# A change to a kernel

A Trainium2 kernel in Tile for eight cores. Each change is traced through the code before it is run; then its result is given, and at the end why.

## The inputs

From the reference program:

~~~python
kernel_name = 'mk_cond_seq_d2_seqx_r2_fd05ed'
~~~

The reference program's inputs, by name, type and shape, before any split over the cores:

~~~text
x: bfloat16 [2, 2048, 512]
cond_1024: bfloat16 [2, 512]
L0_cond_Wm: bfloat16 [512, 3072]
L0_cond_bm: bfloat16 [3072]
L0_cond_Lam_re: bfloat16 [128]
L0_cond_Lam_im: bfloat16 [128]
L0_cond_B_re: bfloat16 [128, 512]
L0_cond_B_im: bfloat16 [128, 512]
L0_cond_C_re: bfloat16 [512, 128]
L0_cond_C_im: bfloat16 [512, 128]
L0_cond_D_diag: bfloat16 [512]
L0_cond_log_step: bfloat16 [128]
L0_cond_Wc: bfloat16 [512, 1024]
L0_cond_bc: bfloat16 [1024]
L0_cond_W1: bfloat16 [512, 2048]
L0_cond_b1: bfloat16 [2048]
L0_cond_W2: bfloat16 [2048, 512]
L0_cond_b2: bfloat16 [512]
L1_cond_ln_g: bfloat16 [512]
L1_cond_ln_b: bfloat16 [512]
L1_cond_Wg: bfloat16 [512, 512]
L1_cond_bg: bfloat16 [512]
L1_cond_Wb: bfloat16 [512, 512]
L1_cond_bb: bfloat16 [512]
L1_cond_Wqkv: bfloat16 [1536, 512]
L1_cond_bqkv: bfloat16 [1536]
L1_cond_Wp: bfloat16 [512, 512]
L1_cond_bp: bfloat16 [512]
L1_cond_W1: bfloat16 [2048, 512]
L1_cond_b1: bfloat16 [2048]
L1_cond_W2: bfloat16 [512, 2048]
L1_cond_b2: bfloat16 [512]
~~~

## The kernel

This version passes the check below. Parts that the changes do not touch are left out, as marked.

~~~python
import contextlib
import math
import concourse.bass as bass
from concourse import mybir
from concourse.kernels.custom_comms.operand import DstId, remote_transfer
from concourse.libnrt import PhysicalAddress, get_dma_mask_from_physical, logical_to_physical_core_id
from concourse.masks import make_identity
ACT = mybir.ActivationFunctionType
ALU = mybir.AluOpType
F32 = mybir.dt.float32
BF = mybir.dt.bfloat16
ds = bass.ds
W8 = ("core_a", "core_b", "hbm")
W4 = ("core_b", "hbm")
GROUPS = [list(range(8))]
MAGIC = 12582912.0
EXP_SHIFT = -40.0
HK = 2080
def input_shard_spec():
    return {
        "x": ("core_a", W4, None),
        "L0_cond_Wm": (None, W8),
        "L0_cond_bm": (W8,),
        "L0_cond_Wc": (None, W8),
        "L0_cond_bc": (W8,),
        "L1_cond_Wg": (W4, None),
        "L1_cond_Wb": (W4, None),
        "L1_cond_bg": (W4,),
        "L1_cond_bb": (W4,),
    }
def chip_core(arm, rank):
    base = arm.logical - arm.logical % 8
    return logical_to_physical_core_id(base + rank, arm.node_id_4, trn_type="TRN2")
def dst_id(phys):
    pa = PhysicalAddress.from_phys(phys)
    return DstId(rid=pa.rid, pnc=pa.pnc)
def kernel(tc, ins, outs):
    nc = tc.nc
    V, S, G, T, SY = nc.vector, nc.scalar, nc.gpsimd, nc.tensor, nc.sync
# ... lines 40 to 42 left out
    def P(name, shape, dt=F32):
        return per.tile(shape, dt, name=name)
    ident = P("ident", [128, 128], BF)
    yy = P("yy", [128, 4, 512])
    qT = P("qT", [128, 4, 512], BF)
    kv = P("kv", [128, 2, HK], BF)
    kvr = P("kvr", [128, 2, 3, HK], BF)
    oall = P("oall", [128, 8, 512], BF)
    odram = nc.dram_tensor("odram", [3, 8, 128, 512], BF)
    WpT = P("WpT", [128, 4, 512], BF)
    Grow = P("Grow", [128, 512])
    Srow = P("Srow", [128, 512])
    Brow = P("Brow", [128, 512])
    gff = P("gff", [128, 512])
    W2 = P("W2", [128, 16, 512], BF)
    WT = P("WT", [128, 3, 4, 512], BF)
    h3 = P("h3", [128, 4, 512], BF)
    nr = P("nr", [128, 4, 512], BF)
    cols = P("cols", [128, 64])
    rws = P("rws", [128, 16])
    rwb = P("rwb", [128, 16], BF)
    rowT = P("rowT", [16, 128], BF)
    bpT = P("bpT", [4, 128], BF)
# ... lines 66 to 88 left out
    W1 = w1p.tile([128, 4, 2048], BF, name="W1")
# ... lines 90 to 96 left out
    def Q(name, shape, dt=F32):
        return sp.tile(shape, dt, name=name)
    def mmt():
        return pmm.tile([128, 512], F32, name="mm", tag="mm")
    def trt():
        return ptr.tile([128, 1024], BF, name="tr", tag="tr")
# ... lines 103 to 122 left out
    cc = glob.enter_context(tc.collective(
        replica_groups=GROUPS, shared_outs=[cg[:], gall[:], zall[:], kvr[:], oall[:], odram[:, :, :, :]], sems=13))
    man = contextlib.ExitStack()
    man.enter_context(tc.manual_schedule())
    def bcast(slot, dst, src):
        inc = cc.remote_dma_broadcast_einops(dst[:], src[:], remote_sem=cc.sems[slot], repeat="R p f -> S p R f")
        cc.wait_inc(cc.sems[slot], inc, acquire=[dst[:]])
    def vec_rows(nm):
        return ins[nm][:].rearrange("(t p) -> t p", p=128)
# ... lines 132 to 135 left out
        G.dma_start(out=rowsL[i:i + 1, :], in_=vec_rows(nm))
    make_identity(nc, ident[:])
    G.iota(ioa[:, 0:512], pattern=[[1, 512]], base=0, channel_multiplier=0, allow_small_or_imprecise_dtypes=True)
    def ld_x(t):
        SY.dma_start(out=x_sb[:, t, :], in_=ins["x"][0, 128 * t:128 * t + 128, :])
# ... lines 141 to 156 left out
    for i, (v_, m_) in enumerate(((1.0, 1.0), (512.0, 1.0), (1024.0, 513.0), (1536.0, 1025.0))):
# ... lines 158 to 161 left out
    def ln_stats(src):
        st = wk.tile([128, 6], F32, name="st", tag="st")
        mv = wk.tile([128, 2], F32, name="mv", tag="mv")
        V.bn_stats(st[:], src)
        V.bn_aggr(mv[:], st[:])
        V.tensor_scalar(mv[:, 1:2], mv[:, 1:2], 1e-5, None, op0=ALU.add)
        return mv
    def ln_rstd(mv):
        rs = wk.tile([128, 1], F32, name="rs", tag="rs")
        G.tensor_tensor(rs[:], mv[:, 1:2], mhalf[:], op=ALU.pow)
        return rs
    def ln_norm(dst, src, mv, rs):
        V.tensor_scalar(dst, src, mv[:, 0:1], rs, op0=ALU.subtract, op1=ALU.mult)
    def ln_apply(src, dst):
        mv = ln_stats(src)
        ln_norm(dst, src, mv, ln_rstd(mv)[:])
    def evac_scaled(dst, src, scale, shift, on_act):
        if on_act and shift is None:
            S.activation(dst, src, ACT.Copy, scale=scale)
        elif on_act:
            S.activation(dst, src, ACT.Identity, scale=scale, bias=shift)
        elif shift is None:
            V.tensor_scalar(dst, src, scale, None, op0=ALU.mult)
        else:
            V.tensor_scalar(dst, src, scale, shift, op0=ALU.mult, op1=ALU.add)
    def ln_norm_act(dst, src, mv, rs):
        nm = wk.tile([128, 1], F32, name="nm", tag="nm")
        G.tensor_scalar(nm[:], mv[:, 0:1], rs, -1.0, op0=ALU.mult, op1=ALU.mult)
        S.activation(dst, src, ACT.Identity, scale=rs, bias=nm[:])
    def ln_stats2(s0, s1):
        st = [wk.tile([128, 6], F32, name="st", tag="st") for _ in range(2)]
        mv = wk.tile([128, 2, 2], F32, name="mv2", tag="mv2")
        V.bn_stats(st[0][:], s0)
        V.bn_stats(st[1][:], s1)
        for i in range(2):
            V.bn_aggr(mv[:, i, :], st[i][:])
        V.tensor_scalar(mv[:, :, 1], mv[:, :, 1], 1e-5, None, op0=ALU.add)
        return mv
    def ln_rstd2(mv):
        rs = wk.tile([128, 2], F32, name="rs2", tag="rs2")
        G.tensor_tensor(rs[:], mv[:, :, 1], mhalf[:].to_broadcast([128, 2]), op=ALU.pow)
        return [(mv[:, i, :], rs[:, i:i + 1]) for i in range(2)]
    def half_T_mm(hf, tiles):
        for t in range(2):
            for d in range(4):
                T.transpose(tiles[d // 2][:, 256 * (d % 2) + 128 * t:256 * (d % 2) + 128 * t + 128],
                            nr[:, 2 * hf + t, 128 * d:128 * d + 128], ident[:])
    def half_T(hf, tiles, dst, scale, shift, act=(0, 1)):
        half_T_mm(hf, tiles)
        for d in (0, 2, 1, 3):
            evac_scaled(dst[:, d, 256 * hf:256 * hf + 256], tiles[d // 2][:, 256 * (d % 2):256 * (d % 2) + 256], scale[:, d:d + 1],
                        None if shift is None else shift[:, d:d + 1], act[d // 2])
    def warm(n):
        wt = mmt()
        for _ in range(n):
            T.matmul(wt[:], ident[:], wsrc, start=True, stop=True)
    colC = Q("colC", [128, 4])
    colL = Q("colL", [128, 3])
# ... lines 220 to 230 left out
    BT = Q("BT", [128, 2, 4, 128], BF)
    zz = Q("zz", [128, 2, 512], BF)
    th = zz[:].rearrange("p a b -> p (a b)").bitcast(F32)
    pm = mmt()
    tTv = tT[:].rearrange("p (b t) -> p t b", b=2)
    def cond_mm(j):
        for t in range(4):
            w = Wm[:, t, 128 * j:128 * j + 128] if j < 3 else Wc[:, t, :]
            T.matmul(pm[:, 2 * j:2 * j + 2], w, tTv[:, t, :], start=(t == 0), stop=(t == 3), skip_group_check=True)
    pa = trt()
    T.transpose(pa[:, 0:8], rowsC[:], ident[0:8, 0:8])
    V.tensor_copy(tT[:], pa[:, 0:8])
    st1 = [wk.tile([128, 6], F32, name="st", tag="st") for _ in range(4)]
    mv1 = [wk.tile([128, 2, 2], F32, name="mv2", tag="mv2") for _ in range(2)]
    def ln1_aggr(k):
        for i in range(2):
            V.bn_aggr(mv1[k][:, i, :], st1[2 * k + i][:])
        V.tensor_scalar(mv1[k][:, :, 1], mv1[k][:, :, 1], 1e-5, None, op0=ALU.add)
    V.bn_stats(st1[0][:], x_sb[:, 0, :])
    pM = trt()
    T.transpose(pM[:, 0:4], rowsM[:], ident[0:4, 0:4])
    for j in range(4):
        cond_mm(j)
    pL = mmt()[:].bitcast(BF)
    T.transpose(pL[:, 0:3], rowsL[:], ident[0:3, 0:3])
    V.tensor_copy(colC[:], pM[:, 0:4])
    V.tensor_tensor(cgs[:].rearrange("p (j b) -> p j b", b=2), pm[:, 0:8].rearrange("p (j b) -> p j b", b=2),
                    colC[:].unsqueeze(2).to_broadcast([128, 4, 2]), op=ALU.add)
    bcast(0, cg, cgs)
    G.memset(Cc[:, :, :, 0:1], 0.0)
    G.memset(rowsB[:, 0:1], 0.0)
    for i, nm in enumerate(("L0_cond_C_re", "L0_cond_C_im")):
        SY.dma_start(out=Cc[:, i, :, :], in_=ins[nm][:, :].rearrange("(t p) c -> p t c", p=128))
    offB = {}
# ... lines 265 to 275 left out
    for i in range(2):
        V.bn_aggr(mv1[0][:, i, :], st1[i][:])
    V.tensor_scalar(sm[:, 4:5], tu, MAGIC, MAGIC, op0=ALU.add, op1=ALU.subtract)
    V.tensor_scalar(mv1[0][:, :, 1], mv1[0][:, :, 1], 1e-5, None, op0=ALU.add)
    V.tensor_tensor(tu, tu, sm[:, 4:5], op=ALU.subtract)
    V.tensor_tensor(a_, lre, dt_, op=ALU.mult)
    n01 = ln_rstd2(mv1[0])
# ... lines 283 to 293 left out
    def ln1_T(t):
        for d in range(4):
            T.transpose(pu_t[d // 2][:, 512 * (d % 2) + 128 * t:512 * (d % 2) + 128 * t + 128], nr[:, t, 128 * d:128 * d + 128], ident[:])
    V.tensor_scalar(ph[:, 0:512], th, MAGIC, MAGIC, op0=ALU.add, op1=ALU.subtract)
    V.tensor_tensor(ph[:, 0:512], th, ph[:, 0:512], op=ALU.subtract)
    ln_norm_act(nr[:, 3, :], x_sb[:, 3, :], *n23[1])
    ln_norm(nr[:, 2, :], x_sb[:, 2, :], *n23[0])
# ... lines 301 to 303 left out
    G.tensor_scalar(phs[:], phv[:], MAGIC, None, op0=ALU.add)
    G.tensor_scalar(phs[:], phs[:], MAGIC, None, op0=ALU.subtract)
    G.tensor_tensor(ph[:, 512:516], phv[:], phs[:], op=ALU.subtract)
    warm(6)
    pB = mmt()[:].bitcast(BF)
    for i, Bm in enumerate((Bre, Bim)):
        for d in range(4):
            T.transpose(pB[:, 512 * i + 128 * d:512 * i + 128 * d + 128], Bm[:, 128 * d:128 * d + 128], ident[:])
    ln1_T(0)
    ln1_T(1)
# ... lines 314 to 318 left out
    nc.scalar.preload_act_table_set("trig_and_small")
    pb = mmt()[:].bitcast(BF)
    T.transpose(pb[:, 0:nB], rowsB[0:nB, :], ident[0:nB, 0:nB])
    warm(2)
    def bcol(nm, n):
        return colB[:, offB[nm]:offB[nm] + n]
# ... lines 325 to 345 left out
    for i in range(2):
        pu = mmt()
        for d in range(4):
            T.matmul(pu[:], BT[:, i, d, :], uT[:, d, :], start=(d == 0), stop=(d == 3))
# ... lines 350 to 353 left out
    for d in range(4):
        V.tensor_scalar(Gdg[:, d, :], ident[:], mflat[:, 8 + d:9 + d], None, op0=ALU.mult)
    V.tensor_tensor(Dg, bcol("L0_cond_D_diag", 4), mflat[:, 8:12], op=ALU.mult)
    for d in range(4):
        V.tensor_scalar(Ddg[:, d, :], ident[:], Dg[:, d:d + 1], None, op0=ALU.mult)
    pC = [mmt(), mmt()]
    for i in range(2):
        for d in range(4):
            T.matmul(pC[i][:, 128 * d:128 * d + 128], Cc[:, i, d, :], Gdg[:, d, :], start=True, stop=True, skip_group_check=True)
    nr_, ni_, den = sm[:, 8:9], sm[:, 9:10], sm[:, 5:6]
    c2r, c2i, c2in, c2rn = sm[:, 16:17], sm[:, 17:18], sm[:, 18:19], sm[:, 19:20]
# ... lines 365 to 375 left out
    G.tensor_tensor(sm[:, 15:16], ni_, lre, op=ALU.mult)
    G.tensor_tensor(sm[:, 15:16], sm[:, 14:15], sm[:, 15:16], op=ALU.subtract)
    G.tensor_tensor(c2r, sm[:, 13:14], sm[:, 11:12], op=ALU.mult)
    G.tensor_tensor(c2in, sm[:, 15:16], sm[:, 11:12], op=ALU.mult)
# ... lines 380 to 395 left out
    for j in range(3):
        n = 3 - j
        st0 = (1 + j) * 4
        for Tb, mu in ((TabA, muA), (TabB, muB)):
            G.tensor_copy(Tb[:, st0:st0 + 5 * (n - 1) + 1:5, :], mu[:, 1 + j:2 + j, :].to_broadcast([128, n, 2]))
    Cg = Q("Cg", [128, 2, 512], BF)
    G.tensor_tensor(Cg[:, 0, :], Ctm[:, 0, :], Ctm[:, 1, :], op=ALU.add)
    def tmp(k):
        return tw.tile([128, 512], BF, name="tmp" + k, tag="tmp" + k)
    vv = Q("vv", [128, 2, 512], BF)
    zend = Q("zend", [128, 2])
    rb = rr.to_broadcast([128, 512])
    tA, tB, tC, tD = tmp("a"), tmp("b"), tmp("a"), tmp("b")
    V.tensor_tensor(tA[:], Ub[:, 0, :], cosT, op=ALU.mult)
# ... lines 410 to 412 left out
    V.tensor_tensor(vv[:, 0, :], tA[:], tB[:], op=ALU.add)
    V.tensor_tensor(vv[:, 1, :], tD[:], tC[:], op=ALU.subtract)
    for i in range(2):
        V.tensor_tensor_scan(zz[:, i, :], rb, vv[:, i, :], 0.0, op0=ALU.mult, op1=ALU.add)
# ... lines 417 to 425 left out
    G.tensor_tensor(Aff, Aff, t1, op=ALU.mult)
    G.tensor_tensor(Bff, ccol[:, 4:8], t1, op=ALU.mult)
    G.tensor_tensor(Bff, Bff, mflat[:, 12:16], op=ALU.add)
    G.tensor_copy(ones[:], ident[0:16, 0:16].unsqueeze(2).to_broadcast([16, 16, 128]))
    xs = Q("xs", [128, 2, 512], BF)
    tA, tB, tC, tD = tmp("a"), tmp("b"), tmp("a"), tmp("b")
    V.tensor_tensor(tA[:], zz[:, 0, :], cosT, op=ALU.mult)
    V.tensor_tensor(tB[:], zz[:, 1, :], sinT, op=ALU.mult)
    V.tensor_tensor(Cg[:, 1, :], Ctm[:, 2, :], Ctm[:, 3, :], op=ALU.add)
    V.tensor_tensor(xs[:, 0, :], tA[:], tB[:], op=ALU.subtract)
    V.tensor_tensor(tC[:], zz[:, 0, :], sinT, op=ALU.mult)
    V.tensor_tensor(tD[:], zz[:, 1, :], cosT, op=ALU.mult)
    V.tensor_tensor(xs[:, 1, :], tC[:], tD[:], op=ALU.add)
    WTv = WT[:].rearrange("p c d n -> p (c d n)")
    WpTv = WpT[:].rearrange("p d n -> p (d n)")
    def wtrans(k, pw):
        for m in range(8):
            idx = 8 * k + m
            c, d, g = idx // 16, (idx // 4) % 4, idx % 4
            T.transpose(pw[:, 128 * m:128 * m + 128], Wq[:, c, g, 128 * d:128 * d + 128], ident[:])
    def wptrans(k, pw):
        for m in range(8):
            idx = 8 * k + m
            d, o = idx // 4, idx % 4
            T.transpose(pw[:, 128 * m:128 * m + 128], Wp[:, o, 128 * d:128 * d + 128], ident[:])
    def wt_out(k, pw):
        if k < 6:
            S.activation(WTv[:, 1024 * k:1024 * k + 1024], pw, ACT.Copy)
        else:
            S.activation(WpTv[:, 1024 * (k - 6):1024 * (k - 6) + 1024], pw, ACT.Copy, scale=1.0 / math.sqrt(512.0))
    def wt_do(k, pw):
        (wtrans if k < 6 else wptrans)(k % 6, pw)
        wt_out(k, pw)
    pys = [mmt() for _ in range(4)]
    for t in range(4):
        tt = slice(128 * t, 128 * t + 128)
        T.matmul(pys[t][:], ident[:], x_sb[:, t, :], start=True, stop=False, skip_group_check=True)
        for d in range(4):
            T.matmul(pys[t][:, 128 * d:128 * d + 128], uT[:, d, tt], Ddg[:, d, :], start=False, stop=False, skip_group_check=True)
    for k in (2, 3):
        wt_do(k, trt()[:])
    for k in (0, 1):
        wt_do(k, mmt()[:].bitcast(BF))
    for k in (4, 5):
        wt_do(k, trt()[:])
    for i in range(2):
        for t in range(4):
            T.matmul(pys[t][:], xs[:, i, 128 * t:128 * t + 128], Cg[:, i, :], start=False, stop=False, skip_group_check=True)
        wt_do(6 + i, mmt()[:].bitcast(BF))
    warm_to = trt()[:].bitcast(F32)
    for _ in range(3):
        T.matmul(warm_to, ident[:], wsrc, start=True, stop=True)
    nc.scalar.preload_act_table_set("gelu_apprx_tanh_and_others")
    Xi = Q("Xi", [128, 3])
    jk = Q("jk", [128, 8])
    zo = zall[:, ds(vb_i * 4, 4), :]
    for i, Tb in enumerate((TabA, TabB)):
        V.scalar_tensor_tensor(jk[:].rearrange("p (s t) -> p s t", t=2), Tb[:, ds(vc_i * 4, 4), :], 1.0, zo, op0=ALU.mult, op1=ALU.mult, accum_out=Xi[:, i:i + 1])
    V.tensor_scalar(Xi[:, 2:3], Xi[:, 1:2], -1.0, None, op0=ALU.mult)
    CX = Q("CX", [128, 2, 512], BF)
# ... lines 486 to 494 left out
    for t in range(4):
        SY.dma_start(out=W1[:, :, 512 * t:512 * t + 512], in_=ins["L0_cond_W1"][:, 512 * t:512 * t + 512].rearrange("(d p) c -> p d c", p=128))
        if t == 1:
            SY.dma_start(out=Wg[:], in_=ins["L1_cond_Wg"][:, :])
            SY.dma_start(out=Wb[:], in_=ins["L1_cond_Wb"][:, :])
            SY.dma_start(out=cbc[:], in_=ins["cond_1024"][:, :].partition_broadcast(128))
            SY.dma_start(out=b2row[:], in_=ins["L0_cond_b2"][:].unsqueeze(0))
            SY.dma_start(out=bqkv[:], in_=ins["L1_cond_bqkv"][:].rearrange("(g p c) -> p g c", p=128, c=3))
    for t in range(4):
        SY.dma_start(out=W2[:, 4 * t:4 * t + 4, :], in_=ins["L0_cond_W2"][512 * t:512 * t + 512, :].rearrange("(t p) c -> p t c", p=128))
    for t in range(4):
        for i, Tx in enumerate((Tre, Tim)):
            T.matmul(pys[t][:], Tx[:, 128 * t:128 * t + 128], CX[:, i, :], start=False, stop=(i == 1), skip_group_check=True)
    warm(8)
    nT = hTn = None
    hp_pool = []
    def ln2(hf):
        t0, t1_ = 2 * hf, 2 * hf + 1
        m0 = ln_stats(pys[t0][:])
        r0_ = ln_rstd(m0)
        m1 = ln_stats(pys[t1_][:])
        r1_ = ln_rstd(m1)
        ln_norm_act(nr[:, t0, :], pys[t0][:], m0, r0_[:])
        ln_norm(nr[:, t1_, :], pys[t1_][:], m1, r1_[:])
    nT = x_sb
    ln2(0)
    half_T(0, (trt(), trt()), nT, Aff, Bff)
    for t in range(2):
        S.activation(yy[:, t, :], pys[t][:], ACT.Copy)
    ln2(1)
    gb = Q("gb", [128, 2])
    junk = tmp("a")
    ownc = cbc[:, ds(vb_i, 1), :].rearrange("p o n -> p (o n)")
    V.scalar_tensor_tensor(junk[:], Wg[:], 1.0, ownc, op0=ALU.mult, op1=ALU.mult, accum_out=gb[:, 0:1])
    V.scalar_tensor_tensor(junk[:], Wb[:], 1.0, ownc, op0=ALU.mult, op1=ALU.mult, accum_out=gb[:, 1:2])
    V.tensor_tensor(gb[:], gb[:], colB[:, 0:2], op=ALU.add)
    bcast(2, gall, gb)
    V.tensor_copy(bqc[:], bqkv[:])
    def bc_row(dst, base, rt_):
        pr = mmt()
        for d in range(4):
            T.matmul(pr[:, 128 * d:128 * d + 128], ones[0:rt_.shape[0], base + d, :], rt_[:], start=True, stop=True, skip_group_check=True)
        V.tensor_copy(dst[:], pr[:])
    def rows_a():
        V.tensor_copy(gam[:], gall[:, ds(vb_i * 4, 4), :])
        gcol, btcol = gam[:, :, 0], gam[:, :, 1]
        V.tensor_tensor(rws[:, 4:8], gcol, bcol("L1_cond_ln_g", 4), op=ALU.mult)
        V.tensor_tensor(t1, gcol, bcol("L1_cond_ln_b", 4), op=ALU.mult)
        V.tensor_tensor(rws[:, 8:12], t1, btcol, op=ALU.add)
        V.tensor_copy(rws[:, 0:4], mflat[:, 20:24])
        V.memset(rws[:, 12:16], 0.0)
        V.tensor_copy(rwb[:], rws[:])
        V.tensor_copy(shb[:], rws[:, 8:12])
        prow = mmt()[:].bitcast(BF)
        T.transpose(prow[0:16, 0:128], rwb[:], ident[:])
        V.tensor_copy(rowT[:], prow[0:16, 0:128])
    def rows_b1():
        psb = mmt()
        for i, c in enumerate((0, 2)):
            for g in range(4):
                for d in range(4):
                    T.matmul(psb[:, 4 * i + g:4 * i + g + 1], WT[:, c, d, 128 * g:128 * g + 128], shb[:, d:d + 1], start=(d == 0), stop=(d == 3), skip_group_check=True)
        V.tensor_tensor(qb[:], psb[:, 0:4], bqc[:, :, 0], op=ALU.add)
        V.tensor_tensor(vbc[:], psb[:, 4:8], bqc[:, :, 2], op=ALU.add)
    def rows_b2():
        psb2 = mmt()
        for o in range(4):
            for d in range(4):
                T.matmul(psb2[:, o:o + 1], WpT[:, d, 128 * o:128 * o + 128], vbc[:, d:d + 1], start=(d == 0), stop=(d == 3), skip_group_check=True)
        V.tensor_tensor(bpc[:], psb2[:, 0:4], bcol("L1_cond_bp", 4), op=ALU.add)
    def rows_c1():
        pbt = mmt()[:].bitcast(BF)
        T.transpose(pbt[0:4, 0:128], bpc[:], ident[:])
        V.tensor_copy(bpT[:], pbt[0:4, 0:128])
    def rows_c2():
        bc_row(Brow, 0, bpT)
        bc_row(Grow, 4, rowT)
        bc_row(Srow, 8, rowT)
    hT = h1p.tile([128, 16, 256], BF, name="hT")
    b1c = bcol("L0_cond_b1", 16)
    def ffn1(hf, f2s):
        cc_ = slice(256 * hf, 256 * hf + 256)
        for f2 in f2s:
            pf = mmt()
            for k in range(2):
                f = 2 * f2 + k
                for d in range(4):
                    T.matmul(pf[:, 256 * k:256 * k + 256], W1[:, d, 128 * f:128 * f + 128], nT[:, d, cc_], start=(d == 0), stop=(d == 3), skip_group_check=True)
            for k in range(2):
                f = 2 * f2 + k
                S.activation(hT[:, f, :], pf[:, 256 * k:256 * k + 256], ACT.Gelu_apprx_tanh, bias=b1c[:, f:f + 1])
    def ffn2_mm(pf, t, fs):
        if 0 in fs:
            T.matmul(pf[:], one1[:], b2row[:], start=True, stop=False, skip_group_check=True)
        for f in fs:
            T.matmul(pf[:], hT[:, f, 128 * (t % 2):128 * (t % 2) + 128], W2[:, f, :], start=False, stop=(f == 15), skip_group_check=True)
    def ffn2_out(pf, t):
        z = wz.tile([128, 512], F32, name="z", tag="z")
        V.tensor_tensor(z[:], pf[:], gff[:], op=ALU.mult)
        V.tensor_tensor(yy[:, t, :], yy[:, t, :], z[:], op=ALU.add)
        ln_apply(yy[:, t, :], nr[:, t, :])
    def kv_k(hf, pt, g2):
        for gg_ in range(2):
            for d in range(4):
                T.matmul(pt[:, 256 * gg_:256 * gg_ + 256], WT[:, 1, d, 128 * (2 * g2 + gg_):128 * (2 * g2 + gg_) + 128],
                         h3[:, d, 256 * hf:256 * hf + 256], start=(d == 0), stop=(d == 3), skip_group_check=True)
        V.tensor_copy(kv[:, hf, 512 * g2:512 * g2 + 512], pt[:])
    def kv_q(hf, pt, g2):
        for gg_ in range(2):
            g = 2 * g2 + gg_
            for d in range(4):
                T.matmul(pt[:, 256 * gg_:256 * gg_ + 256], WT[:, 0, d, 128 * g:128 * g + 128],
                         h3[:, d, 256 * hf:256 * hf + 256], start=(d == 0), stop=(d == 3), skip_group_check=True)
        for gg_ in range(2):
            g = 2 * g2 + gg_
            V.tensor_scalar(qT[:, g, 256 * hf:256 * hf + 256], pt[:, 256 * gg_:256 * gg_ + 256], qb[:, g:g + 1], None, op0=ALU.add)
    def kv_v(hf, pt, t2):
        t = 2 * hf + t2
        for d in range(4):
            T.matmul(pt[:], h3[:, d, 128 * t:128 * t + 128], WT[:, 2, d, :], start=(d == 0), stop=(d == 3))
        V.tensor_copy(kv[:, hf, 1024 + 528 * t2:1024 + 528 * t2 + 528].rearrange("p (h e) -> p h e", e=33)[:, :, 0:32],
                      pt[:].rearrange("p (h e) -> p h e", e=32))
    for hf in range(2):
        for t2 in range(2):
            G.memset(kv[:, hf, 1024 + 528 * t2:1024 + 528 * t2 + 528].rearrange("p (h e) -> p h e", e=33)[:, :, 32:33], 1.0)
    ffn1(0, range(2))
    half_T(1, (trt(), trt()), nT, Aff, Bff, (0, 0))
    for t in range(2, 4):
        S.activation(yy[:, t, :], pys[t][:], ACT.Copy)
    ffn1(0, range(2, 8))
    pf = mmt()
    ffn2_mm(pf, 0, range(8))
    rows_a()
    ffn2_mm(pf, 0, range(8, 16))
    bc_row(gff, 0, rowT)
    ffn2_out(pf, 0)
    pf = mmt()
    ffn2_mm(pf, 1, range(16))
    ffn2_out(pf, 1)
    ffn1(1, range(2))
    rows_b1()
    ffn1(1, range(2, 4))
    rows_b2()
    half_T(0, (trt(), trt()), h3, rws[:, 4:8], None, (0, 0))
    ffn1(1, range(4, 6))
    for g2 in range(2):
        kv_k(0, mmt(), g2)
    ffn1(1, range(6, 8))
    nc.scalar.preload_act_table_set("exp_and_others")
    for g2 in range(2):
        kv_q(0, mmt(), g2)
    rows_c1()
    for t2 in range(2):
        kv_v(0, mmt(), t2)
    rows_c2()
    man.close()
    s5s.close()
    ps.close()
    ats = contextlib.ExitStack()
    at = ats.enter_context(tc.sbuf_pool(name="att", bufs=1))
    ptp = ats.enter_context(tc.sbuf_pool(name="pt", bufs=7))
    fp = ats.enter_context(tc.sbuf_pool(name="fin", bufs=2))
    scp = ats.enter_context(tc.psum_pool(name="sc", bufs=2))
    acp = ats.enter_context(tc.psum_pool(name="acc", bufs=1))
    msp = ats.enter_context(tc.psum_pool(name="msc", bufs=1))
    part = at.tile([128, 4, 4, 132], F32, name="part")
    oTs = at.tile([128, 4, 512], BF, name="oTs")
    def misc():
        return msp.tile([128, 512], F32, name="ms", tag="ms")
    def send_kv(slot, hf, a, b):
        for arm in tc.SwitchCoreId([mybir.EngineType.Pool], n=512):
            r = arm.logical % 8
            peers = [chip_core(arm, r // 4 * 4 + (r % 4 - j) % 4) for j in (1, 2, 3)]
            for pd in peers:
                assert get_dma_mask_from_physical(arm.pa.phys, pd) == 0xFFFF
            cc.remote_dma_fused([remote_transfer(
                dst_ids=[dst_id(pd) for pd in peers], dma_engine_mask=0xFFFF, remote_sem=cc.sems[slot].sem,
                src=kv[:, hf, a:b], dsts=[kvr[:, hf, j, a:b] for j in range(3)])])
        cc.wait_inc(cc.sems[slot], 48, acquire=[kvr[:, hf, j, a:b] for j in range(3)])
    def send_out(slot, qt, ob):
        for arm in tc.SwitchCoreId([mybir.EngineType.Pool], n=512):
            r = arm.logical % 8
            root = chip_core(arm, 0)
            cc.remote_dma_fused([remote_transfer(
                dst_ids=[dst_id(root)], dma_engine_mask=get_dma_mask_from_physical(arm.pa.phys, root),
                remote_sem=cc.sems[slot].sem, src=ob[:], dst=oall[:, r, :] if qt == 3 else odram[qt, r, :, :])])
            if r == 0:
                tot = sum(get_dma_mask_from_physical(chip_core(arm, q), root).bit_count() for q in range(8))
                cc.wait_inc(cc.sems[slot], tot, acquire=[oall[:]] if qt == 3 else [odram[qt, :, :, :]])
        for arm in tc.SwitchCoreId([mybir.EngineType.SP], n=512):
            if arm.logical % 8 == 0:
                if qt == 3:
                    SY.dma_start(out=out.rearrange("b (c q p) d -> q p (b c) d", c=4, q=4)[qt, :, :, :], in_=oall[:])
                else:
                    SY.dma_start(out=out.rearrange("b (c q p) d -> q (b c) p d", c=4, q=4)[qt, :, :, :], in_=odram[qt, :, :, :])
    send_kv(3, 0, 0, 1024)
    send_kv(4, 0, 1024, HK)
    def ksrc(hf, s, g, h4, kt):
        base = kv[:, hf, :] if s < 0 else kvr[:, hf, s, :]
        return base[32 * h4:32 * h4 + 32, 256 * g + 128 * kt:256 * g + 128 * kt + 128]
    def vsrc(hf, s, h, kt):
        base = kv[:, hf, :] if s < 0 else kvr[:, hf, s, :]
        return base[:, 1024 + 528 * kt + 33 * h:1024 + 528 * kt + 33 * h + 33]
    tasks = []
    def visit(q0, nq, hf, g, srcs, have, done):
        vis = {"q0": q0, "nq": nq, "g": g, "have": have, "done": done, "open": False}
        items = [(vis, 4 * g + h4, hf, s) for s in srcs for h4 in range(4)]
        items[-1][0]["last"] = len(tasks) + len(items) - 1
        tasks.extend(items)
    for g in range(4):
        visit(0, 2, 0, g, [(-1,)], False, False)
    for g in range(4):
        visit(0, 2, 0, g, [(0,), (1,), (2,)], True, False)
    nB_units = len(tasks) // 3
    for g in range(4):
        visit(2, 2, 0, g, [(-1,), (0,), (1,), (2,)], False, False)
    for g in range(4):
        visit(0, 2, 1, g, [(-1,), (0,), (1,), (2,)], True, True)
    for qt in (2, 3):
        for g in range(4):
            visit(qt, 1, 1, g, [(-1, 0), (1, 2)], True, True)
    units = [list(range(i, min(i + 3, len(tasks)))) for i in range(0, len(tasks), 3)]
    def blocks(tk):
        vis, h, hf, s = tk
        return [(src, kt) for src in s for kt in range(2)]
    def emit_S(u):
        st = scp.tile([128, 1536], F32, name="sT", tag="sT")
        todo = []
        for i, n in enumerate(u):
            vis, h, hf, s = tasks[n]
            w = 128 * vis["nq"]
            for j, (src, kt) in enumerate(blocks(tasks[n])):
                todo.append((j, i, h, hf, src, kt, vis["q0"], w))
        todo.sort(key=lambda z: (z[0], z[1]))
        for j, i, h, hf, src, kt, q0, w in todo:
            g, h4 = h // 4, h % 4
            T.matmul(st[:, 512 * i + w * j:512 * i + w * j + w], ksrc(hf, src, g, h4, kt),
                     qT[32 * h4:32 * h4 + 32, g, 128 * q0:128 * q0 + w], start=True, stop=True, tile_position=(32 * h4, 0))
        p = ptp.tile([128, 1536], BF, name="p", tag="p")
        n_ = 512 * len(u)
        S.activation(p[:, 0:n_], st[:, 0:n_], ACT.Exp, bias=nb[:])
        return p
    def finish_group(qt, g):
        ov = part[:, qt, g, :].rearrange("p (h e) -> p h e", e=33)
        rl = fp.tile([128, 4], F32, name="rl", tag="rl")
        V.reciprocal(rl[:], ov[:, :, 32])
        on = fp.tile([128, 128], BF, name="on", tag="on")
        V.tensor_tensor(on[:].rearrange("p (h e) -> p h e", e=32), ov[:, :, 0:32], rl[:].unsqueeze(2).to_broadcast([128, 4, 32]), op=ALU.mult)
        pt_ = misc()[:].bitcast(BF)
        T.transpose(pt_[:, 0:128], on[:], ident[:])
        V.tensor_copy(oTs[:, qt, 128 * g:128 * g + 128], pt_[:, 0:128])
        if g == 3:
            finish_rows(qt)
    def finish_rows(qt):
        pw = misc()
        for d in range(4):
            T.matmul(pw[:], oTs[:, qt, 128 * d:128 * d + 128], WpT[:, d, :], start=(d == 0), stop=(d == 3))
        h1 = fp.tile([128, 512], F32, name="h1", tag="h1")
        V.tensor_tensor(h1[:], pw[:], yy[:, qt, :], op=ALU.add)
        n_ = fp.tile([128, 512], F32, name="n_", tag="n_")
        ln_apply(h1[:], n_[:])
        G.tensor_tensor(h1[:], h1[:], Srow[:], op=ALU.add)
        V.tensor_tensor(n_[:], n_[:], Grow[:], op=ALU.mult)
        ob = fp.tile([128, 512], BF, name="ob", tag="ob")
        V.tensor_tensor(ob[:], n_[:], h1[:], op=ALU.add)
        send_out(7 + qt, qt, ob)
    cur = {}
    def emit_PV(u, p):
        for i, n in enumerate(u):
            tk = tasks[n]
            vis, h, hf, s = tk
            w = 128 * vis["nq"]
            h4 = h % 4
            if not vis["open"]:
                cur["acc"] = acp.tile([128, 264], F32, name="ac", tag="ac")
            acc = cur["acc"]
            for j, (src, kt) in enumerate(blocks(tk)):
                for q in range(vis["nq"]):
                    T.matmul(acc[:, 132 * q + 33 * h4:132 * q + 33 * h4 + 33], p[:, 512 * i + w * j + 128 * q:512 * i + w * j + 128 * q + 128],
                             vsrc(hf, src, h, kt), start=not vis["open"], stop=True, skip_group_check=True)
                    vis["open"] = True
            if n == vis["last"]:
                q0, nq, g = vis["q0"], vis["nq"], vis["g"]
                dst = part[:, q0:q0 + nq, g, :]
                src_ = acc[:, 0:132 * nq].rearrange("p (q e) -> p q e", q=nq)
                if vis["have"]:
                    V.tensor_tensor(dst, src_, dst, op=ALU.add)
                else:
                    V.tensor_copy(dst, src_)
                if vis["done"]:
                    for q in range(q0, q0 + nq):
                        finish_group(q, g)
    for t in range(2):
        G.tensor_tensor(yy[:, t, :], yy[:, t, :], Brow[:], op=ALU.add)
    side = []
    hold = {}
    def add_ffn2(t):
        def first():
            hold["pf"] = misc()
            ffn2_mm(hold["pf"], t, range(0, 4))
        side.append(first)
        for k in (1, 2):
            side.append(lambda k=k: ffn2_mm(hold["pf"], t, range(4 * k, 4 * k + 4)))
        def last():
            ffn2_mm(hold["pf"], t, range(12, 16))
            ffn2_out(hold["pf"], t)
            G.tensor_tensor(yy[:, t, :], yy[:, t, :], Brow[:], op=ALU.add)
        side.append(last)
    add_ffn2(2)
    add_ffn2(3)
    side.append(lambda: half_T(1, (lambda m_: (m_[:, 0:512], m_[:, 512:1024]))(misc()[:].bitcast(BF)), h3, rws[:, 4:8], None, (0, 0)))
    for g2 in range(2):
        side.append(lambda g2=g2: kv_k(1, misc(), g2))
    side.append(lambda: send_kv(5, 1, 0, 1024))
    for g2 in range(2):
        side.append(lambda g2=g2: kv_q(1, misc(), g2))
    for t2 in range(2):
        side.append(lambda t2=t2: kv_v(1, misc(), t2))
    side.append(lambda: send_kv(6, 1, 1024, HK))
    prev = None
    for k, u in enumerate(units):
        p = emit_S(u)
        if prev:
            emit_PV(*prev)
        prev = (u, p)
        if side:
            side.pop(0)()
    emit_PV(*prev)
    glob.close()
    ats.close()
    ffs.close()
    top.close()
~~~

## The check

Each version is built for the chip and then run in the instruction-level simulator with its race detector on. The run must end, and the outputs must be finite and agree with the reference within bounds. A version can fail by a data race, a semaphore race, a deadlock, NaN or inf, wrong values, a read of memory that it has not written, or a refusal by the build. The simulator fills memory that was never written with NaN and refuses most reads of bytes that still belong to an earlier tile. Tile gives a tile its slot at its first write; tiles of one tag take their slots in the order in which the code first writes them, while other ready work may be reordered; a deadlock over slots is found when the kernel is built.

## Change 1, to the kernel above

~~~diff
--- before.py
+++ after.py
@@ -530,8 +530,8 @@
     V.tensor_tensor(gb[:], gb[:], colB[:, 0:2], op=ALU.add)
     bcast(2, gall, gb)
     V.tensor_copy(bqc[:], bqkv[:])
-    def bc_row(dst, base, rt_):
-        pr = mmt()
+    def bc_row(dst, base, rt_, new=None):
+        pr = (new or mmt)()
         for d in range(4):
             T.matmul(pr[:, 128 * d:128 * d + 128], ones[0:rt_.shape[0], base + d, :], rt_[:], start=True, stop=True, skip_group_check=True)
         V.tensor_copy(dst[:], pr[:])
@@ -563,13 +563,19 @@
                 T.matmul(psb2[:, o:o + 1], WpT[:, d, 128 * o:128 * o + 128], vbc[:, d:d + 1], start=(d == 0), stop=(d == 3), skip_group_check=True)
         V.tensor_tensor(bpc[:], psb2[:, 0:4], bcol("L1_cond_bp", 4), op=ALU.add)
     def rows_c1():
-        pbt = mmt()[:].bitcast(BF)
+        pbt = misc()[:].bitcast(BF)
         T.transpose(pbt[0:4, 0:128], bpc[:], ident[:])
         V.tensor_copy(bpT[:], pbt[0:4, 0:128])
-    def rows_c2():
-        bc_row(Brow, 0, bpT)
-        bc_row(Grow, 4, rowT)
-        bc_row(Srow, 8, rowT)
+    def send_kv(slot, hf, a, b):
+        for arm in tc.SwitchCoreId([mybir.EngineType.Pool], n=512):
+            r = arm.logical % 8
+            peers = [chip_core(arm, r // 4 * 4 + (r % 4 - j) % 4) for j in (1, 2, 3)]
+            for pd in peers:
+                assert get_dma_mask_from_physical(arm.pa.phys, pd) == 0xFFFF
+            cc.remote_dma_fused([remote_transfer(
+                dst_ids=[dst_id(pd) for pd in peers], dma_engine_mask=0xFFFF, remote_sem=cc.sems[slot].sem,
+                src=kv[:, hf, a:b], dsts=[kvr[:, hf, j, a:b] for j in range(3)])])
+        cc.wait_inc(cc.sems[slot], 48, acquire=[kvr[:, hf, j, a:b] for j in range(3)])
     hT = h1p.tile([128, 16, 256], BF, name="hT")
     b1c = bcol("L0_cond_b1", 16)
     def ffn1(hf, f2s):
@@ -593,25 +599,23 @@
         V.tensor_tensor(z[:], pf[:], gff[:], op=ALU.mult)
         V.tensor_tensor(yy[:, t, :], yy[:, t, :], z[:], op=ALU.add)
         ln_apply(yy[:, t, :], nr[:, t, :])
-    def kv_k(hf, pt, g2):
-        for gg_ in range(2):
-            for d in range(4):
-                T.matmul(pt[:, 256 * gg_:256 * gg_ + 256], WT[:, 1, d, 128 * (2 * g2 + gg_):128 * (2 * g2 + gg_) + 128],
-                         h3[:, d, 256 * hf:256 * hf + 256], start=(d == 0), stop=(d == 3), skip_group_check=True)
-        V.tensor_copy(kv[:, hf, 512 * g2:512 * g2 + 512], pt[:])
-    def kv_q(hf, pt, g2):
-        for gg_ in range(2):
+    def kq_mm(c, hf, pt, g2, gs=(0, 1)):
+        for gg_ in gs:
             g = 2 * g2 + gg_
             for d in range(4):
-                T.matmul(pt[:, 256 * gg_:256 * gg_ + 256], WT[:, 0, d, 128 * g:128 * g + 128],
+                T.matmul(pt[:, 256 * gg_:256 * gg_ + 256], WT[:, c, d, 128 * g:128 * g + 128],
                          h3[:, d, 256 * hf:256 * hf + 256], start=(d == 0), stop=(d == 3), skip_group_check=True)
+    def k_out(hf, pt, g2):
+        V.tensor_copy(kv[:, hf, 512 * g2:512 * g2 + 512], pt[:])
+    def q_out(hf, pt, g2):
         for gg_ in range(2):
             g = 2 * g2 + gg_
             V.tensor_scalar(qT[:, g, 256 * hf:256 * hf + 256], pt[:, 256 * gg_:256 * gg_ + 256], qb[:, g:g + 1], None, op0=ALU.add)
-    def kv_v(hf, pt, t2):
+    def v_mm(hf, pt, t2, dd=range(4)):
         t = 2 * hf + t2
-        for d in range(4):
-            T.matmul(pt[:], h3[:, d, 128 * t:128 * t + 128], WT[:, 2, d, :], start=(d == 0), stop=(d == 3))
+        for d in dd:
+            T.matmul(pt[:], h3[:, d, 128 * t:128 * t + 128], WT[:, 2, d, :], start=(d == 0), stop=(d == 3), skip_group_check=True)
+    def v_out(hf, pt, t2):
         V.tensor_copy(kv[:, hf, 1024 + 528 * t2:1024 + 528 * t2 + 528].rearrange("p (h e) -> p h e", e=33)[:, :, 0:32],
                       pt[:].rearrange("p (h e) -> p h e", e=32))
     for hf in range(2):
@@ -638,15 +642,16 @@
     half_T(0, (trt(), trt()), h3, rws[:, 4:8], None, (0, 0))
     ffn1(1, range(4, 6))
     for g2 in range(2):
-        kv_k(0, mmt(), g2)
+        pt = mmt()
+        kq_mm(1, 0, pt, g2)
+        k_out(0, pt, g2)
+    send_kv(3, 0, 0, 1024)
     ffn1(1, range(6, 8))
     nc.scalar.preload_act_table_set("exp_and_others")
     for g2 in range(2):
-        kv_q(0, mmt(), g2)
-    rows_c1()
-    for t2 in range(2):
-        kv_v(0, mmt(), t2)
-    rows_c2()
+        pt = mmt()
+        kq_mm(0, 0, pt, g2)
+        q_out(0, pt, g2)
     man.close()
     s5s.close()
     ps.close()
@@ -661,16 +666,6 @@
     oTs = at.tile([128, 4, 512], BF, name="oTs")
     def misc():
         return msp.tile([128, 512], F32, name="ms", tag="ms")
-    def send_kv(slot, hf, a, b):
-        for arm in tc.SwitchCoreId([mybir.EngineType.Pool], n=512):
-            r = arm.logical % 8
-            peers = [chip_core(arm, r // 4 * 4 + (r % 4 - j) % 4) for j in (1, 2, 3)]
-            for pd in peers:
-                assert get_dma_mask_from_physical(arm.pa.phys, pd) == 0xFFFF
-            cc.remote_dma_fused([remote_transfer(
-                dst_ids=[dst_id(pd) for pd in peers], dma_engine_mask=0xFFFF, remote_sem=cc.sems[slot].sem,
-                src=kv[:, hf, a:b], dsts=[kvr[:, hf, j, a:b] for j in range(3)])])
-        cc.wait_inc(cc.sems[slot], 48, acquire=[kvr[:, hf, j, a:b] for j in range(3)])
     def send_out(slot, qt, ob):
         for arm in tc.SwitchCoreId([mybir.EngineType.Pool], n=512):
             r = arm.logical % 8
@@ -687,8 +682,9 @@
                     SY.dma_start(out=out.rearrange("b (c q p) d -> q p (b c) d", c=4, q=4)[qt, :, :, :], in_=oall[:])
                 else:
                     SY.dma_start(out=out.rearrange("b (c q p) d -> q (b c) p d", c=4, q=4)[qt, :, :, :], in_=odram[qt, :, :, :])
-    send_kv(3, 0, 0, 1024)
-    send_kv(4, 0, 1024, HK)
+    man2 = contextlib.ExitStack()
+    man2.enter_context(tc.manual_schedule(engines={
+        mybir.EngineType.PE, mybir.EngineType.Activation, mybir.EngineType.DVE, mybir.EngineType.Pool}))
     def ksrc(hf, s, g, h4, kt):
         base = kv[:, hf, :] if s < 0 else kvr[:, hf, s, :]
         return base[32 * h4:32 * h4 + 32, 256 * g + 128 * kt:256 * g + 128 * kt + 128]
@@ -734,39 +730,65 @@
         n_ = 512 * len(u)
         S.activation(p[:, 0:n_], st[:, 0:n_], ACT.Exp, bias=nb[:])
         return p
-    def finish_group(qt, g):
-        ov = part[:, qt, g, :].rearrange("p (h e) -> p h e", e=33)
-        rl = fp.tile([128, 4], F32, name="rl", tag="rl")
-        V.reciprocal(rl[:], ov[:, :, 32])
-        on = fp.tile([128, 128], BF, name="on", tag="on")
-        V.tensor_tensor(on[:].rearrange("p (h e) -> p h e", e=32), ov[:, :, 0:32], rl[:].unsqueeze(2).to_broadcast([128, 4, 32]), op=ALU.mult)
-        pt_ = misc()[:].bitcast(BF)
-        T.transpose(pt_[:, 0:128], on[:], ident[:])
-        V.tensor_copy(oTs[:, qt, 128 * g:128 * g + 128], pt_[:, 0:128])
+    defer = []
+    def later(k, fn):
+        defer.append((k, fn))
+    def finish(k, q0, nq, g):
+        qs = range(q0, q0 + nq)
+        final = q0 == 3
+        on = fp.tile([128, 2, 128], BF, name="on", tag="on")
+        for i, qt in enumerate(qs):
+            ov = part[:, qt, g, :].rearrange("p (h e) -> p h e", e=33)
+            rl = fp.tile([128, 4], F32, name="rl", tag="rl")
+            V.reciprocal(rl[:], ov[:, :, 32])
+            V.tensor_tensor(on[:, i, :].rearrange("p (h e) -> p h e", e=32), ov[:, :, 0:32], rl[:].unsqueeze(2).to_broadcast([128, 4, 32]), op=ALU.mult)
+        def turn():
+            if final and g == 3:
+                pt_ = scp.tile([128, 1536], F32, name="sT", tag="sT")[:].bitcast(BF)
+            else:
+                pt_ = misc()[:].bitcast(BF)
+            for i in range(nq):
+                T.transpose(pt_[:, 128 * i:128 * i + 128], on[:, i, :], ident[:])
+            V.tensor_copy(oTs[:, q0:q0 + nq, 128 * g:128 * g + 128], pt_[:, 0:128 * nq].rearrange("p (q e) -> p q e", q=nq))
+        later(k + 1, turn)
+        if final and g == 2:
+            later(k + 2, lambda: wp_mm(3, range(3)))
         if g == 3:
-            finish_rows(qt)
-    def finish_rows(qt):
-        pw = misc()
-        for d in range(4):
-            T.matmul(pw[:], oTs[:, qt, 128 * d:128 * d + 128], WpT[:, d, :], start=(d == 0), stop=(d == 3))
+            if final:
+                later(k + 1, lambda: wp_mm(3, range(3, 4)))
+                later(k + 1, lambda: rows(3))
+            else:
+                for i, qt in enumerate(qs):
+                    later(k + 2 + 3 * i, lambda qt=qt: wp_mm(qt, range(2)))
+                    later(k + 3 + 3 * i, lambda qt=qt: wp_mm(qt, range(2, 4)))
+                    later(k + 3 + 3 * i, lambda qt=qt: rows(qt))
+    def wp_mm(qt, ds_):
+        if 0 in ds_:
+            hold["pw"] = misc()
+        for d in ds_:
+            T.matmul(hold["pw"][:], oTs[:, qt, 128 * d:128 * d + 128], WpT[:, d, :], start=(d == 0), stop=(d == 3), skip_group_check=True)
+    def rows(qt):
         h1 = fp.tile([128, 512], F32, name="h1", tag="h1")
-        V.tensor_tensor(h1[:], pw[:], yy[:, qt, :], op=ALU.add)
-        n_ = fp.tile([128, 512], F32, name="n_", tag="n_")
-        ln_apply(h1[:], n_[:])
-        G.tensor_tensor(h1[:], h1[:], Srow[:], op=ALU.add)
-        V.tensor_tensor(n_[:], n_[:], Grow[:], op=ALU.mult)
+        V.tensor_tensor(h1[:], hold["pw"][:], yy[:, qt, :], op=ALU.add)
+        hs = fp.tile([128, 512], F32, name="hs", tag="hs")
+        G.tensor_tensor(hs[:], h1[:], Srow[:], op=ALU.add)
+        mv = ln_stats(h1[:])
+        rs = ln_rstd(mv)
+        hm = fp.tile([128, 512], F32, name="hm", tag="hm")
+        V.scalar_tensor_tensor(hm[:], h1[:], mv[:, 0:1], Grow[:], op0=ALU.subtract, op1=ALU.mult)
         ob = fp.tile([128, 512], BF, name="ob", tag="ob")
-        V.tensor_tensor(ob[:], n_[:], h1[:], op=ALU.add)
+        V.scalar_tensor_tensor(ob[:], hm[:], rs[:], hs[:], op0=ALU.mult, op1=ALU.add)
         send_out(7 + qt, qt, ob)
     cur = {}
-    def emit_PV(u, p):
+    hold = {}
+    def emit_PV(k, u, p):
         for i, n in enumerate(u):
             tk = tasks[n]
             vis, h, hf, s = tk
             w = 128 * vis["nq"]
             h4 = h % 4
             if not vis["open"]:
-                cur["acc"] = acp.tile([128, 264], F32, name="ac", tag="ac")
+                cur["acc"] = acp.tile([128, 512], F32, name="ac", tag="ac")
             acc = cur["acc"]
             for j, (src, kt) in enumerate(blocks(tk)):
                 for q in range(vis["nq"]):
@@ -782,44 +804,82 @@
                 else:
                     V.tensor_copy(dst, src_)
                 if vis["done"]:
-                    for q in range(q0, q0 + nq):
-                        finish_group(q, g)
-    for t in range(2):
-        G.tensor_tensor(yy[:, t, :], yy[:, t, :], Brow[:], op=ALU.add)
+                    finish(k, q0, nq, g)
     side = []
-    hold = {}
+    def va(t2):
+        pt = misc() if t2 == 0 else acp.tile([128, 512], F32, name="ac", tag="ac")
+        v_mm(0, pt, t2)
+        v_out(0, pt, t2)
+    def first_v():
+        va(0)
+        va(1)
+        send_kv(4, 0, 1024, HK)
+    side += [None, first_v]
     def add_ffn2(t):
-        def first():
-            hold["pf"] = misc()
-            ffn2_mm(hold["pf"], t, range(0, 4))
-        side.append(first)
-        for k in (1, 2):
-            side.append(lambda k=k: ffn2_mm(hold["pf"], t, range(4 * k, 4 * k + 4)))
-        def last():
-            ffn2_mm(hold["pf"], t, range(12, 16))
-            ffn2_out(hold["pf"], t)
+        cuts = [0, 2, 5, 7, 10, 13, 16]
+        def piece(i):
+            if i == 0:
+                hold["pf"] = misc()
+            ffn2_mm(hold["pf"], t, range(cuts[i], cuts[i + 1]))
+            if i == 5:
+                ffn2_out(hold["pf"], t)
+        side.extend([lambda i=i: piece(i) for i in range(6)])
+    add_ffn2(2)
+    side.append(None)
+    add_ffn2(3)
+    side.append(rows_c1)
+    side.append(lambda: bc_row(Brow, 0, bpT, misc))
+    def turn_b():
+        m_ = misc()[:].bitcast(BF)
+        half_T(1, (m_[:, 0:512], m_[:, 512:1024]), h3, rws[:, 4:8], None, (0, 0))
+    side.append(lambda: bc_row(Grow, 4, rowT, misc))
+    side.append(turn_b)
+    def add_kq(c, out_fn):
+        for g2 in range(2):
+            def piece(g2, i):
+                if i == 0:
+                    hold["kq"] = misc()
+                kq_mm(c, 1, hold["kq"], g2, (i,))
+                if i == 1:
+                    out_fn(1, hold["kq"], g2)
+            side.extend([lambda g2=g2, i=i: piece(g2, i) for i in range(2)])
+    side.append(None)
+    add_kq(0, q_out)
+    def add_brow():
+        for t in range(4):
             G.tensor_tensor(yy[:, t, :], yy[:, t, :], Brow[:], op=ALU.add)
-        side.append(last)
-    add_ffn2(2)
-    add_ffn2(3)
-    side.append(lambda: half_T(1, (lambda m_: (m_[:, 0:512], m_[:, 512:1024]))(misc()[:].bitcast(BF)), h3, rws[:, 4:8], None, (0, 0)))
-    for g2 in range(2):
-        side.append(lambda g2=g2: kv_k(1, misc(), g2))
+    add_kq(1, k_out)
     side.append(lambda: send_kv(5, 1, 0, 1024))
-    for g2 in range(2):
-        side.append(lambda g2=g2: kv_q(1, misc(), g2))
     for t2 in range(2):
-        side.append(lambda t2=t2: kv_v(1, misc(), t2))
+        def vpiece(t2, i):
+            if i == 0:
+                hold["v"] = misc()
+            v_mm(1, hold["v"], t2, range(2 * i, 2 * i + 2))
+            if i == 1:
+                v_out(1, hold["v"], t2)
+        side.extend([lambda t2=t2, i=i: vpiece(t2, i) for i in range(2)])
     side.append(lambda: send_kv(6, 1, 1024, HK))
-    prev = None
-    for k, u in enumerate(units):
-        p = emit_S(u)
-        if prev:
-            emit_PV(*prev)
-        prev = (u, p)
+    side.append(add_brow)
+    side.append(lambda: bc_row(Srow, 8, rowT, misc))
+    ps_ = {}
+    nU = len(units)
+    for k in range(nU + 2):
+        if k < nU:
+            ps_[k] = emit_S(units[k])
+        if k >= 2:
+            emit_PV(k, units[k - 2], ps_.pop(k - 2))
+        due = [f for kk, f in defer if kk <= k]
+        defer[:] = [(kk, f) for kk, f in defer if kk > k]
+        for f in due:
+            f()
         if side:
-            side.pop(0)()
-    emit_PV(*prev)
+            f = side.pop(0)
+            if f:
+                f()
+    while defer:
+        defer.sort(key=lambda z: z[0])
+        defer.pop(0)[1]()
+    man2.close()
     glob.close()
     ats.close()
     ffs.close()
~~~

### Trace

1. The hunks, in order.
 - `bc_row` takes an optional tile maker `new`.
 - `rows_c1` moves from `mmt` to `misc`; `rows_c2` goes; `send_kv` moves up unchanged.
 - `kv_k`, `kv_q`, `kv_v` split into `kq_mm`, `v_mm` and `k_out`, `q_out`, `v_out`.
 - The half-0 tail: K, then `send_kv(3, ...)`, then Q. V, `rows_c1` and the rows leave the first manual section.
 - `man2` fixes the order on PE, Activation, DVE and Pool through the attention part.
 - `finish_group` and `finish_rows` become `finish`, `wp_mm`, `rows` with a `defer` list; tags `on`, `hs`, `hm`, `ms`, `sT`.
 - `emit_PV` takes `k`; tag `ac` grows to 512 columns.
 - `side` is rebuilt, and PV runs two units behind S.

2. PSUM space. `sc` has 2 tiles of 1536 fp32, 3 banks each, so 6 banks. `acc` at 512 fp32 is 1 bank and `msc` 1 bank. The sum is 8 of 8, as the skill page on PSUM counts banks. The growth of `ac` from 264 to 512 columns stays inside its bank.

3. The task numbering, since every schedule question depends on it.
 - First visits: 4 x 1 x 4 = 16 tasks, 0 to 15.
 - Second: 4 x 3 x 4 = 48, tasks 16 to 63.
 - Third, `visit(2, 2, 0, g, ...)`: 4 x 16 = 64, tasks 64 to 127.
 - Fourth, `visit(0, 2, 1, ...)`: tasks 128 to 191.
 - `qt` 2 is 192 to 223 and `qt` 3 is 224 to 255.
 - Units of 3 give 86 units; unit u starts at task 3u. Unit 21 holds 63, 64, 65.

4. The `side` numbering, one pop per trip k, after `emit_S` and `emit_PV` of that trip.
 - 0 `None`, 1 `first_v`.
 - `cuts` has 7 entries, so 6 pieces: `add_ffn2(2)` is 2 to 7.
 - 8 `None`; `add_ffn2(3)` is 9 to 14.
 - 15 `rows_c1`, 16 Brow, 17 Grow, 18 `turn_b`, 19 `None`.
 - `add_kq(0, q_out)`: 20 and 21 for `g2` 0, 22 and 23 for `g2` 1.
 - `add_kq(1, k_out)`: 24 to 27; 28 `send_kv(5, ...)`.
 - V pieces 29 to 32; 33 `send_kv(6, ...)`; 34 `add_brow`; 35 Srow.

5. Can the single `ms` slot lock up, with a held tile still to be written while another is first written on the ordered PE queue? Among the side pieces each holder finishes before the next opens: `va(0)` at 1, `pf` 2 to 7, then 9 to 14, then one tile each at 15 to 18, `kq` pairs from 20 to 27, `v` pairs 29 to 32, Srow at 35. The first `done` visit ends at task 143, unit 47, so `finish` runs at k=49, after the side list has ended at 35. Deferred users: for `q0` 0, g=3 ends at task 191, unit 63, k=65: `turn` 66, `wp_mm(0)` 67 and 68, `wp_mm(1)` 70 and 71. For `qt` 2, `turn` falls at 69, 72, 74 and 77, then `wp_mm` at 78 and 79. For `qt` 3, `turn` is at 80, 82, 85; `wp_mm(3, range(3))` opens at 86 and stays open, and the last `turn` at 88 takes an `sT` tile instead. No trip interleaves two `ms` holders, so no slot cycle appears here.

6. The `ac` slot: `va(1)` opens and evacuates it at k=1, and PV first opens it at k=2. Half-0 V is written at k=1 by `v_out`, ahead of the first `vsrc` read at k=2. Remote V is sent there too on slot 4, with `wait_inc(..., 48, acquire=...)` before the reads of `kvr`. That order holds.

7. Half 1 of K and V: task 128 sits in unit 42, so `emit_S` reads `kv[:, 1]` at k=42, after `k_out` at 25 and 27 and the wait of slot 5 at 28. PV of unit 42 runs at k=44, after 32 and 33. Closed by those indices.

8. Half 1 of Q. `emit_S` reads `qT[32 * h4:32 * h4 + 32, g, 128 * q0:128 * q0 + w]`. Tasks 64 and 65 have `q0` 2, `nq` 2, g=0, so they read columns 256 to 511 of `qT[:, 0]`, partitions 0 to 63. Is that half written before trip 21?
 - `q_out(0, pt, g2)` in the first section writes only columns 0 to 255.
 - Columns 256 to 511 come from `q_out(1, hold["kq"], 0)`, called in `piece(0, 1)`, entry 21.
 - Trip 20: `emit_S(units[20])` covers tasks 60 to 62 (`q0` 0, written); the side entry is `piece(0, 0)`, matmuls only.
 - Trip 21: `ps_[k] = emit_S(units[k])` comes first, with tasks 63, 64, 65. Only at the end of the trip does `side.pop(0)()` run `piece(0, 1)`, whose `q_out` writes the half.
 So the QK matmuls of tasks 64 and 65 precede the write in the code by one trip.

9. Could an order be restored elsewhere? The dependency tracker orders by code order, so the later `q_out` is a write after the read, not a producer for it. `man2` also fixes PE order, and those score matmuls come ahead of `kq_mm` piece 21. No other printed line writes `qT`; it is a `P` tile of its own. Lines 66 to 88 are left out, but nothing printed there gives a fill. In the old code the half-1 `kv_q` entries were 12 and 13 of the list, well before unit 21; the new list is longer. Unit 22 onwards reads `g` 0 and 1 after the write, and `g` 2 starts at task 96, unit 32, after entry 23. Only unit 21 is early, on every core and every schedule.

10. The remaining new operands. `scalar_tensor_tensor` in `rows` reads SBUF `h1`, `Grow`, `hm`, `hs`, with [128,1] scalars `mv` and `rs`, which the Vector engine takes. `G.tensor_tensor(hs...)` touches only SBUF, as the Trainium skill's PSUM page requires of GpSimd. The algebra (h1 - mean) * Grow * rstd + h1 + Srow equals the old result. `rows` first needs Srow at k=68, and Brow is in `yy` at 34. `bpc` and `ones` are now read after `s5s.close()`; their pools are in left-out lines, so nothing is concluded.

11. Weighing. Banks, slots and the half-1 K/V order hold. Step 8 is certain: unit 21 multiplies by query columns nobody has written. Memory never written holds NaN, so NaN scores could also be how it is noticed, but the first event is the read itself. The forecast is a failure by a read of unwritten memory.

Verdict before the run: it reads memory that it has not written, or goes out of bounds (chance of passing: 4 in 100).

### Result

The version read memory that it had not written, or went out of bounds.

~~~text
concourse.bass_interp.WorkerFailure: Worker process crashed during simulation: 1 (exit code 1), 2 (exit code 1), 3 (exit code 1), 4 (exit code 1), 5 (exit code 1), 6 (exit code 1), 7 (exit code 1), 8 (exit code 1)
Worker 1 raised RuntimeError: Attempt to read data for sbuf tensor qT_99 (id: 8) accessed memory that's uninitialized
(The other workers' errors are in this exception's `raised`, and on stderr.)
~~~

## Trying a fix

Step 8 found this fault: the message's `qT_99` is the tile `qT`, whose columns 256 to 511 for `g` 0 are written at entry 21 but read by unit 21. The `None` at entry 19 causes the missing trip; without it, `q_out` lands at trip 20.

~~~diff
--- before.py
+++ after.py
@@ -844,5 +844,4 @@
                     out_fn(1, hold["kq"], g2)
             side.extend([lambda g2=g2, i=i: piece(g2, i) for i in range(2)])
-    side.append(None)
     add_kq(0, q_out)
     def add_brow():
~~~

`q_out` for `g2` 0 moves to entry 20, before `emit_S(units[21])`; for `g2` 1 it moves to 22, before unit 32. The `ms` holders keep their order and none overlap. K ends at 26, its send moves to 27, and V and its send end at 32, all before unit 42. `ones` and `bpc` were already read at entries 15 to 17 ahead of the reported read. A race hidden behind the first error remains the main risk. Chance of passing: 85 in 100.

The patched version passed the check.

The patched version passed, which confirms that one trip was all that was missing; it was not run on a chip. It cures the fault: the bytes are now written at trip 20, before the read in trip 21. It gives up only the empty entry after `turn_b`, and all that follows moves up one trip. Dropping the `None` between the two `add_ffn2` calls would by the code give the same trip, though no run tested it.

## Why change 1 failed

The rule that decides the case is that Tile takes its dependencies from the order of the code. Each trip calls `emit_S(units[k])` before `side.pop(0)`, so an entry can feed only the units of later trips; a writer with the reader's own number comes too late, and Tile sees only a write after a read. Before the change the half-1 `kv_q` calls stood at entries 12 and 13, which protected the read.

By the code's order a chip would multiply whatever bytes lay there, so it would be harmed too (not run).

The trace in hindsight. The forecast was right. Step 8 decided it, running trips 20 and 21 and placing `emit_S` ahead of the pop that runs `q_out`. Its closing words "by one trip" are wrong: read and write both stand in trip 21, the read first, and one trip is how far the write had to move up. Step 9 holds as well in limiting the early read to unit 21. Step 10 left the pools of `bpc` and `ones` open because their lines are left out. The patched version still runs `rows_c1`, which reads `bpc`, and the `bc_row` calls, which read `ones`, as side entries after `s5s.close()`, so both uses pass. Step 5 is borne out too: a deadlock over slots is found when the kernel is built, and the failing version was built and failed only in simulation.

To carry over. When work is moved into a list popped one entry per loop trip, number the entries and compare each writer's trip with the trip of its first reader, noting whether the pop stands before or after the read within the trip.
